# Output-projection bias in the agent-attention phase: built once and added to the residual on GpSimd instead of in each PSUM accumulation

A Trainium2 kernel in raw Bass, reviewed for correctness before it was run.

## The reference

~~~python
import numpy as np
import jax
import jax.numpy as jnp
def _softmax(x, axis=-1):
    return jax.nn.softmax(x, axis=axis)
def _gelu(x):
    return jax.nn.gelu(x, approximate=True)
def _silu(x):
    return jax.nn.silu(x)
def _sigmoid(x):
    return jax.nn.sigmoid(x)
def _layernorm(x, axis=-1, eps=1e-05):
    m = jnp.mean(x, axis=axis, keepdims=True)
    v = jnp.var(x, axis=axis, keepdims=True)
    return (x - m) / jnp.sqrt(v + eps)
def _scatter_add(tgt, idx, src, axis=0):
    return tgt.at[idx].add(src)
def _segment_sum(src, seg, n):
    return jax.ops.segment_sum(src, seg, n)
kernel_name = 'mk_conv_attn_hybrid_d2_conv_nhwc512_r4_dab20a'
def setup_inputs(seed: int=0):
    np.random.seed(seed)
    _w = jnp.asarray
    def _rec_inputs():
        import jax
        import jax.numpy as jnp
        _gk = jax.random.key(seed)
        x = -0.000125 + 0.9999 * jax.random.normal(jax.random.fold_in(_gk, 1), (32, 16, 32, 128), jnp.float32)
        return x
    x = _rec_inputs()
    def _L0_conv_setup():
        import jax, jax.numpy as jnp
        import numpy as np
        EMB = 128
        HEADS = 8
        N_AGENTS = 16
        SAMPLES = 5
        B, T = (32, 32)
        NEG = -1000000000.0
        key = jax.random.key(seed)
        ks = jax.random.split(key, 12)
        s = 1.0 / np.sqrt(EMB)
        inp = {'x': jax.random.normal(ks[0], (B, N_AGENTS, T, EMB), jnp.float32), 'coalition': jax.random.permutation(ks[1], N_AGENTS).astype(jnp.int32), 'masks': jax.random.randint(ks[2], (SAMPLES, N_AGENTS, N_AGENTS), 0, 2, jnp.int32), 'agent_temporal_mask': jnp.ones((B, T), jnp.int32), 'emb_W': jax.random.normal(ks[3], (N_AGENTS, EMB), jnp.float32), 'Wq': jax.random.uniform(ks[4], (EMB, EMB), jnp.float32, -s, s), 'bq': jnp.zeros((EMB,), jnp.float32), 'Wk': jax.random.uniform(ks[5], (EMB, EMB), jnp.float32, -s, s), 'bk': jnp.zeros((EMB,), jnp.float32), 'Wv': jax.random.uniform(ks[6], (EMB, EMB), jnp.float32, -s, s), 'bv': jnp.zeros((EMB,), jnp.float32), 'Wo': jax.random.uniform(ks[7], (EMB, EMB), jnp.float32, -s, s), 'bo': jnp.zeros((EMB,), jnp.float32)}
        return inp
    _L0_conv_all = _L0_conv_setup()
    _L0_conv_in = {k: v for k, v in _L0_conv_all.items() if k in ('coalition', 'masks', 'agent_temporal_mask', 'emb_W', 'Wq', 'bq', 'Wk', 'bk', 'Wv', 'bv', 'Wo', 'bo')}
    del _L0_conv_all
    def _L1_attn_setup():
        import jax, jax.numpy as jnp
        import numpy as np
        EPS = 1e-06
        H = 8
        def _feature_map(t):
            return jax.nn.elu(t) + 1.0
        key = jax.random.key(seed)
        ks = jax.random.split(key, 4)
        B, L, C = (4, 4096, 128)
        scale = 1.0 / np.sqrt(C)
        x = jax.random.normal(ks[0], (B, L, C), dtype=jnp.float32)
        Wq = jax.random.normal(ks[1], (C, C), dtype=jnp.float32) * scale
        Wk = jax.random.normal(ks[2], (C, C), dtype=jnp.float32) * scale
        Wv = jax.random.normal(ks[3], (C, C), dtype=jnp.float32) * scale
        bq = jnp.zeros((C,), dtype=jnp.float32)
        bk = jnp.zeros((C,), dtype=jnp.float32)
        bv = jnp.zeros((C,), dtype=jnp.float32)
        return {'x': x, 'Wq': Wq, 'bq': bq, 'Wk': Wk, 'bk': bk, 'Wv': Wv, 'bv': bv}
    _L1_attn_all = _L1_attn_setup()
    _L1_attn_in = {k: v for k, v in _L1_attn_all.items() if k in ('Wq', 'bq', 'Wk', 'bk', 'Wv', 'bv')}
    del _L1_attn_all
    def _L1_ffn_setup():
        import jax, jax.numpy as jnp
        import numpy as np
        TOP_K = 2
        def quick_gelu(x):
            return x * jax.nn.sigmoid(1.702 * x)
        key = jax.random.key(seed)
        ks = jax.random.split(key, 6)
        B, S, H, I, E = (8, 1024, 128, 256, 8)
        s_h = 1.0 / np.sqrt(H).astype(np.float32)
        s_i = 1.0 / np.sqrt(I).astype(np.float32)
        return {'hidden_states': jax.random.normal(ks[0], (B, S, H), jnp.float32), 'router_w': jax.random.normal(ks[1], (H, E), jnp.float32) * s_h, 'router_b': jnp.zeros((E,), jnp.float32), 'gate_up_proj': jax.random.normal(ks[2], (E, H, 2 * I), jnp.float32) * s_h, 'gate_up_proj_bias': jnp.zeros((E, 2 * I), jnp.float32), 'down_proj': jax.random.normal(ks[3], (E, I, H), jnp.float32) * s_i, 'down_proj_bias': jnp.zeros((E, H), jnp.float32)}
    _L1_ffn_all = _L1_ffn_setup()
    _L1_ffn_in = {k: v for k, v in _L1_ffn_all.items() if k in ('router_w', 'router_b', 'gate_up_proj', 'gate_up_proj_bias', 'down_proj', 'down_proj_bias')}
    del _L1_ffn_all
    return {'x': x, 'L0_conv_coalition': _L0_conv_in['coalition'], 'L0_conv_masks': _L0_conv_in['masks'], 'L0_conv_agent_temporal_mask': _L0_conv_in['agent_temporal_mask'], 'L0_conv_emb_W': _L0_conv_in['emb_W'], 'L0_conv_Wq': _L0_conv_in['Wq'], 'L0_conv_bq': _L0_conv_in['bq'], 'L0_conv_Wk': _L0_conv_in['Wk'], 'L0_conv_bk': _L0_conv_in['bk'], 'L0_conv_Wv': _L0_conv_in['Wv'], 'L0_conv_bv': _L0_conv_in['bv'], 'L0_conv_Wo': _L0_conv_in['Wo'], 'L0_conv_bo': _L0_conv_in['bo'], 'L1_attn_Wq': _L1_attn_in['Wq'], 'L1_attn_bq': _L1_attn_in['bq'], 'L1_attn_Wk': _L1_attn_in['Wk'], 'L1_attn_bk': _L1_attn_in['bk'], 'L1_attn_Wv': _L1_attn_in['Wv'], 'L1_attn_bv': _L1_attn_in['bv'], 'L1_ffn_router_w': _L1_ffn_in['router_w'], 'L1_ffn_router_b': _L1_ffn_in['router_b'], 'L1_ffn_gate_up_proj': _L1_ffn_in['gate_up_proj'], 'L1_ffn_gate_up_proj_bias': _L1_ffn_in['gate_up_proj_bias'], 'L1_ffn_down_proj': _L1_ffn_in['down_proj'], 'L1_ffn_down_proj_bias': _L1_ffn_in['down_proj_bias']}
def reference(x, L0_conv_coalition, L0_conv_masks, L0_conv_agent_temporal_mask, L0_conv_emb_W, L0_conv_Wq, L0_conv_bq, L0_conv_Wk, L0_conv_bk, L0_conv_Wv, L0_conv_bv, L0_conv_Wo, L0_conv_bo, L1_attn_Wq, L1_attn_bq, L1_attn_Wk, L1_attn_bk, L1_attn_Wv, L1_attn_bv, L1_ffn_router_w, L1_ffn_router_b, L1_ffn_gate_up_proj, L1_ffn_gate_up_proj_bias, L1_ffn_down_proj, L1_ffn_down_proj_bias):
    import jax
    import jax.numpy as jnp
    def _L0_conv_ref(x, coalition, masks, agent_temporal_mask, emb_W, Wq, bq, Wk, bk, Wv, bv, Wo, bo):
        import jax, jax.numpy as jnp
        import numpy as np
        EMB = 128
        HEADS = 8
        N_AGENTS = 16
        SAMPLES = 5
        B, T = (32, 32)
        NEG = -1000000000.0
        b, n_a, t, e = x.shape
        hd = e // HEADS
        xi = jnp.transpose(x, (0, 2, 1, 3)).reshape(b * t, n_a, e)
        xi = xi + emb_W[coalition][None, :, :]
        def proj(W, bias):
            y = jnp.einsum('bae,ef->baf', xi, W) + bias
            return y.reshape(b * t, n_a, HEADS, hd).transpose(0, 2, 1, 3)
        q, k, v = (proj(Wq, bq), proj(Wk, bk), proj(Wv, bv))
        scores = jnp.einsum('bhqd,bhkd->bhqk', q, k) / jnp.sqrt(jnp.float32(hd))
        eye = jnp.eye(n_a, dtype=jnp.float32)
        m = masks.astype(jnp.float32) * (1.0 - eye) + eye
        masked = jnp.where(m[:, None, None, :, :] > 0, scores[None], NEG)
        attn = jax.nn.softmax(masked, axis=-1)
        out_h = jnp.einsum('sbhqk,bhkd->bhqd', attn, v) / SAMPLES
        out = out_h.transpose(0, 2, 1, 3).reshape(b * t, n_a, e)
        out = jnp.einsum('bae,ef->baf', out, Wo) + bo
        return out.reshape(b, t, n_a, e).transpose(0, 2, 1, 3)
    def _L1_attn_ref(x, Wq, bq, Wk, bk, Wv, bv):
        import jax, jax.numpy as jnp
        import numpy as np
        EPS = 1e-06
        H = 8
        def _feature_map(t):
            return jax.nn.elu(t) + 1.0
        B, L, C = x.shape
        D = C // H
        q = (x @ Wq + bq).reshape(B, L, H, D)
        k = (x @ Wk + bk).reshape(B, L, H, D)
        v = (x @ Wv + bv).reshape(B, L, H, D)
        Q = _feature_map(q)
        K = _feature_map(k)
        S = v.shape[1]
        v_scaled = v / S
        KV = jnp.einsum('nshd,nshv->nhdv', K, v_scaled)
        Z = 1.0 / (jnp.einsum('nlhd,nhd->nlh', Q, K.sum(axis=1)) + EPS)
        out = jnp.einsum('nlhd,nhdv,nlh->nlhv', Q, KV, Z) * S
        return out.reshape(B, L, C)
    def _L1_ffn_ref(hidden_states, router_w, router_b, gate_up_proj, gate_up_proj_bias, down_proj, down_proj_bias):
        import jax, jax.numpy as jnp
        import numpy as np
        TOP_K = 2
        def quick_gelu(x):
            return x * jax.nn.sigmoid(1.702 * x)
        B, S, H = hidden_states.shape
        E = router_b.shape[0]
        x = hidden_states.reshape(-1, H)
        T = x.shape[0]
        logits = x @ router_w + router_b
        top_w, sel = jax.lax.top_k(logits, TOP_K)
        top_w = jax.nn.softmax(top_w, axis=-1)
        tok_w = jnp.zeros((T, E), x.dtype).at[jnp.arange(T)[:, None], sel].add(top_w)
        def body(acc, params):
            Wgu, bgu, Wd, bd, w_e = params
            gu = x @ Wgu + bgu
            gate, up = jnp.split(gu, 2, axis=-1)
            act = (up + 1.0) * quick_gelu(gate)
            out = act @ Wd + bd
            return (acc + out * w_e[:, None], None)
        acc0 = jnp.zeros((T, H), x.dtype)
        acc, _ = jax.lax.scan(body, acc0, (gate_up_proj, gate_up_proj_bias, down_proj, down_proj_bias, tok_w.T))
        return acc.reshape(B, S, H)
    def _gn(v, G=32, eps=1e-05):
        B_, H_, W_, C_ = v.shape
        g = v.reshape(B_, H_, W_, G, C_ // G)
        m = jnp.mean(g, axis=(1, 2, 4), keepdims=True)
        s = jnp.var(g, axis=(1, 2, 4), keepdims=True)
        return ((g - m) / jnp.sqrt(s + eps)).reshape(v.shape)
    def _ln_c(v, eps=1e-06):
        m = jnp.mean(v, axis=-1, keepdims=True)
        s = jnp.var(v, axis=-1, keepdims=True)
        return (v - m) / jnp.sqrt(s + eps)
    def _ln_t(v, eps=1e-05):
        m = jnp.mean(v, axis=-1, keepdims=True)
        s = jnp.var(v, axis=-1, keepdims=True)
        return (v - m) / jnp.sqrt(s + eps)
    def _to_tokens(v):
        B_, H_, W_, C_ = v.shape
        return v.reshape(B_, H_ * W_, C_)
    def _from_tokens(t, like):
        return t.reshape(like.shape)
    x = x + _L0_conv_ref(_gn(x), L0_conv_coalition, L0_conv_masks, L0_conv_agent_temporal_mask, L0_conv_emb_W, L0_conv_Wq, L0_conv_bq, L0_conv_Wk, L0_conv_bk, L0_conv_Wv, L0_conv_bv, L0_conv_Wo, L0_conv_bo)
    t = _to_tokens(x)
    t = t + _L1_attn_ref(_ln_t(t), L1_attn_Wq, L1_attn_bq, L1_attn_Wk, L1_attn_bk, L1_attn_Wv, L1_attn_bv)
    t = t + _L1_ffn_ref(_ln_t(t), L1_ffn_router_w, L1_ffn_router_b, L1_ffn_gate_up_proj, L1_ffn_gate_up_proj_bias, L1_ffn_down_proj, L1_ffn_down_proj_bias)
    x = _from_tokens(t, x)
    return x
_drawn_inputs = setup_inputs
def setup_inputs(seed=0):
    import zlib
    import numpy as np
    out = dict(_drawn_inputs(seed))
    spreads = {'L0_conv_bq': (0.0, 0.1),
     'L0_conv_bk': (0.0, 0.8),
     'L0_conv_bv': (0.0, 0.1),
     'L0_conv_bo': (0.0, 0.1),
     'L1_attn_bq': (0.0, 0.509),
     'L1_attn_bk': (0.0, 0.672),
     'L1_attn_bv': (0.0, 0.1),
     'L1_ffn_router_b': (0.0, 0.1),
     'L1_ffn_gate_up_proj_bias': (0.0, 0.1),
     'L1_ffn_down_proj_bias': (0.0, 0.1)}
    factors = {}
    for name, (base, spread) in spreads.items():
        noise = np.random.default_rng([zlib.crc32(name.encode()), seed]).standard_normal(out[name].shape)
        drawn = base * np.exp(spread * noise) if base else spread * noise
        out[name] = jnp.asarray(drawn.astype(out[name].dtype))
    for name, factor in factors.items():
        out[name] = (out[name] * factor).astype(out[name].dtype)
    return out
~~~

## The kernel before

This version passed the check below.

Parts that the change does not touch are left out, as marked.

~~~python
from contextlib import ExitStack
import numpy as np
import concourse.bass as bass
from concourse import mybir
F32, F16, BF16, I32 = mybir.dt.float32, mybir.dt.float16, mybir.dt.bfloat16, mybir.dt.int32
ALU = mybir.AluOpType
ACT = mybir.ActivationFunctionType
AX = mybir.AxisListType
P = 128
B, A, T, C = 32, 16, 32, 128
H, HD = 8, 16
S = 5
TILES = A * T // P
TOK = A * T
PAIRS = B // 2
GROUP = 4
WS = 64.0
QG = 1.702
GN_EPS, LN_EPS, ATT_EPS = 1e-5, 1e-5, 1e-6
TABLE_STEP = 18
E, I = 8, 256
BLOCK = 256
REGION = B * TOK + BLOCK
BLOCKS = 2 * B * TOK // BLOCK + E
TURN = 8
TURNS = BLOCKS // TURN
NOW = TURN + 2
ROW = C + 4
LN_STEPS, ROUTE_STEPS, PLACE_STEPS = 7, 22, 15
NO_SLOT = 1e6
HALF = 64
CONST = {}
def _constants():
# ... lines 34 to 46 left out
    put(0, "eye_qk", np.tile(np.eye(A), (S, 1)))
# ... lines 48 to 50 left out
    put(1, "rank_of", np.tile(float(E) - np.arange(E), (P, 8)))
    put(1, "region", np.tile(np.arange(E) * float(REGION), (P, 8)))
    put(1, "block_no", np.tile(np.arange(BLOCKS) * 1.0, (P, 1)))
# ... lines 54 to 56 left out
EARLY, LATE = _constants()
# ... lines 58 to 67 left out
def most(count, top):
    return min(count, top) if isinstance(count, int) else count
def pipelined(eng, steps, depth, unroll, work):
    def body(m, n):
        for together in work:
# ... lines 73 to 86 left out
        body(m, m)
def agent_attention(nc, cst, resid, ones16, x, coalition, masks, emb_W, Wq, bq, Wk, bk, Wv, bv, Wo, bo, consts):
    with ExitStack() as ctx:
        def sb(name, shape, dt=F32):
            return ctx.enter_context(nc.sbuf_tensor(name, shape, dt))
        def sem(name):
            return ctx.enter_context(nc.semaphore(name))
        x_tok = x.rearrange("b a (tl j) c -> b (a tl) (j c)", j=TILES)
        ident, group, block8 = const(cst, "ident"), const(cst, "group"), const(cst, "block8")
        parity, pair_of = const(cst, "parity"), const(cst, "pair_of")
        w_f = sb("w_f", [P, 4, C])
        bias0 = sb("bias0", [P, 4])
        bq_par = sb("bq_par", [P, 2])
        bk_pair = sb("bk_pair", [P, 4])
        bo_row = sb("bo_row", [1, C])
        brow = sb("brow", [1, C])
        bo_hl = sb("bo_hl", [64, TOK], F16)
        inv16 = sb("inv16", [64, P], F16)
        emb16 = sb("emb16", [A, C])
        embT = sb("embT", [P, A])
        coal = sb("coal", [A, 1], I32)
        shift = sb("shift", [P, B, A])
        gst6 = sb("gst6", [P, B, 6])
        gsum = sb("gsum", [P, 2, B])
        gmean = sb("gmean", [P, 2, B])
        gtmp = sb("gtmp", [P, 2, B])
        half = sb("half", [P, B])
        rstd = sb("rstd", [P, B])
        nmr = sb("nmr", [P, B])
        mraw = sb("mraw", [S * A, A], I32)
        mflt = sb("mflt", [S * A, A])
        mrep = sb("mrep", [S * A, H, A])
        mkq = sb("mkq", [P, S, A])
        msum = sb("msum", [P, A, HALF])
        mspread = sb("mspread", [P, A // 2, P])
        xb = sb("xb", [P, 2, TOK])
        xi = sb("xi", [P, 2, TOK])
        qm = sb("qm", [P, 2, T, 2, A])
        km = sb("km", [P, 2, T, 4, A])
        v32 = sb("v32", [P, 6, TOK])
        vm = sb("vm", [P, 2, TILES * H, 4, HD])
        sm = sb("sm", [P, 2, TOK])
        rmax = sb("rmax", [P, 2, T])
        pt = sb("pt", [P, 2, TOK])
        pm = sb("pm", [P, 2, TILES * H, 2, A])
        recip = sb("recip", [P, A // 2, 2 * TILES * H])
        o32 = sb("o32", [P, 2, TOK])
        ot32 = sb("ot32", [P, 2, TOK])
        ps = ctx.enter_context(nc.psum_tensor("ps", [P, 8, TOK], F32))
        bank_xy, bank_q, bank_k, bank_vo, bank_s, bank_t, bank_d = (ps[:, n, :] for n in range(7))
        s = Named({n: sem(n) for n in """
            consts_in weights_in masks_in coal_in emb_in r0_in r1_in r2_in r3_in r4_in r5_in r6_in r7_in x0_in x1_in
            setup_v spread_done half_set setup_pe gT_psum gst_done gvar_done gsum_done gmean_psum rstd_done
            xT_psum xi_done q_psum k_psum v_psum q0_done q1_done km_done v32_done vm_done
            s_psum rmax_done sm_done e_done et_psum et_done d_psum recip_done w_psum pm_done
            o_psum o32_done ot_psum ot32_done y_psum x1_done""".split()})
        x_in = [s.x0_in, s.x1_in]
        r_in = [s.r0_in, s.r1_in, s.r2_in, s.r3_in, s.r4_in, s.r5_in, s.r6_in, s.r7_in]
        block = ctx.enter_context(nc.Block())
        @block.sync
        def _(sp):
            sp.dma_start(cst[:], consts).then_inc(s.consts_in, 16)
            sp.dma_start(coal[:], coalition.rearrange("(a o) -> a o", o=1)).then_inc(s.coal_in, 16)
            sp.dma_start(mraw[:], masks.rearrange("s q k -> (s q) k")).then_inc(s.masks_in, 16)
            for n, w in enumerate((Wq, Wk, Wv, Wo)):
                sp.dma_start(w_f[:, n, :], w).then_inc(s.weights_in, 16)
            for n, v in enumerate((bq, bk, bv)):
                sp.dma_start(bias0[:, n:n + 1], v.rearrange("(c o) -> c o", o=1)).then_inc(s.weights_in, 16)
            sp.dma_start(bo_row[:], bo.rearrange("(o c) -> o c", o=1)).then_inc(s.weights_in, 16)
            for g, loaded in enumerate(r_in):
                part = slice(GROUP * g, GROUP * (g + 1))
                sp.dma_start(resid[:, part, :], x_tok[part].rearrange("b p c -> p b c")).then_inc(loaded, 16)
            def second_pass(m):
                for u in range(2):
                    need(sp, s.xT_psum, 2 * m + u - 1)
                    sp.dma_start(xb[:, u, :], x_tok[2 * m + u]).then_inc(x_in[u], 16)
            second_pass(0)
            with sp.Fori(1, PAIRS) as m:
                second_pass(m)
        @block.gpsimd
        def _(pool):
            g = nc.gpsimd
            g.memset(half[:], -0.5).then_inc(s.half_set, 1)
            pool.wait_ge(s.coal_in, 16)
            g.indirect_dma_start(emb16[:], None, emb_W, bass.IndirectOffsetOnAxis(ap=coal[:], axis=0)).then_inc(s.emb_in, 16)
            pool.wait_ge(s.half_set, 1)
            pool.wait_ge(s.gvar_done, 1)
            g.tensor_tensor(rstd[:], gtmp[:, 1, :], half[:], ALU.pow).then_inc(s.rstd_done, 1)
            def values(k, ring, u):
                e, slot = 2 * k + u, 2 * ring + u
                need(pool, s.v32_done, e + 1)
                need(pool, s.o_psum, e - 1)
                full = v32[:, slot, :].rearrange("p (n d) -> p n d", d=HD)
                mask = pair_of[:, 0:1].rearrange("p (n d) -> p n d", d=1).to_broadcast([P, TILES * H, HD])
                g.tensor_tensor(vm[:, u, :, 0, :], full, mask, ALU.mult)
                for n in range(1, 4):
                    ins = g.tensor_scalar(vm[:, u, :, n, :], full, pair_of[:, n:n + 1], None, ALU.mult)
                ins.then_inc(s.vm_done, 1)
            pipelined(pool, PAIRS, 4, 3, [(2, values, 0), (2, values, 1)])
        @block.scalar
        def _(act):
            a = nc.scalar
            def exp(k, ring, u):
                c = 2 * k + u
                need(act, s.sm_done, c + 1)
                a.activation(sm[:, u, :], sm[:, u, :], ACT.Exp, scale=HD ** -0.5).then_inc(s.e_done, 1)
            def et(k, ring, u):
                c = 2 * k + u
                need(act, s.et_psum, c + 1)
                need(act, s.pm_done, c - 1)
                a.activation(pt[:, u, :], bank_t, ACT.Copy).then_inc(s.et_done, 1)
            def odd_queries(k, ring):
                need(act, s.q_psum, 2 * k + 2)
                need(act, s.s_psum, 2 * k)
                for r in range(2):
                    ins = a.activation(qm[:, 1, :, r, :], bank_q.rearrange("p (t a) -> p t a", a=A), ACT.Identity,
                                       bias=bq_par[:, r:r + 1], scale=parity[:, r:r + 1])
# ... lines 204 to 217 left out
            def o(k, ring, u):
                e = 2 * k + u
                need(act, s.o_psum, e + 1)
                need(act, s.ot_psum, e - 1)
                a.activation(o32[:, u, :].rearrange("p (n h d) -> p h n d", n=4, h=H), bank_vo.rearrange("p (h n d) -> p h n d", n=4, h=H),
                             ACT.Copy, scale=1.0 / S).then_inc(s.o32_done, 1)
            def ot(k, ring, u):
                e = 2 * k + u
                need(act, s.ot_psum, e + 1)
                need(act, s.y_psum, e - 1)
                a.activation(ot32[:, u, :], bank_t, ACT.Copy).then_inc(s.ot32_done, 1)
            act.wait_ge(s.setup_v, TABLE_STEP)
            pipelined(act, PAIRS, 4, 3, [
                (1, exp, 0), (3, o, 0), (3, o, 1), (1, et, 0), (1, exp, 1), (1, et, 1), (0, v, 0), (3, ot, 0),
                (0, keys, 0), (3, ot, 1), (0, v, 1), (0, odd_queries), (0, keys, 1),
            ])
        @block.tensor
        def _(pe):
            t = nc.tensor
            def first(g):
                pe.wait_ge(r_in[g], 16)
                for b in range(GROUP * g, GROUP * (g + 1)):
                    need(pe, s.gst_done, b - 3)
                    for j in range(TILES):
                        last = t.transpose(ps[:, b % 4, j * P:(j + 1) * P], resid[:, b, j * P:(j + 1) * P], ident)
                    last.then_inc(s.gT_psum, 1)
            pe.wait_ge(s.consts_in, 16)
            first(0)
            pe.wait_ge(s.setup_v, 4)
            t.matmul(ps[:, 4, 0:S * A], mrep[:], ident[0:S * A, 0:S * A], start=True, stop=True).then_inc(s.setup_pe, 1)
            pe.wait_ge(s.emb_in, 16)
            t.transpose(ps[:, 5, 0:A], emb16[:], ident[0:A, 0:A]).then_inc(s.setup_pe, 1)
            pe.wait_ge(s.weights_in, 16 * 8)
            t.matmul(ps[0:1, 6, 0:C], bias0[:, 2:3], w_f[:, 3, :], start=True, stop=True).then_inc(s.setup_pe, 1)
            for g in range(1, B // GROUP):
                first(g)
            pe.wait_ge(s.setup_v, TABLE_STEP)
            pe.wait_ge(s.gst_done, B)
            for q in range(A):
                last = t.transpose(ps[0:HALF, q // 4, (q % 4) * P:(q % 4 + 1) * P], msum[:, q, :], ident)
            last.then_inc(s.setup_pe, 1)
            pe.wait_ge(s.gsum_done, 1)
            t.matmul(ps[:, 7, 0:2 * B], group, gsum[:].rearrange("p n b -> p (n b)"), start=True, stop=True).then_inc(s.gmean_psum, 1)
            pe.wait_ge(s.spread_done, 1)
            def xT(k, ring, u):
                b = 2 * k + u
                need(pe, x_in[u], 16 * k + 16)
                need(pe, s.xi_done, b)
                need(pe, s.x1_done, b - 6 - u)
                for j in range(TILES):
                    at = bank_xy[:, j * P:(j + 1) * P].rearrange("p (g a) -> p a g", a=A)
                    last = t.transpose(at, xb[:, u, j * P:(j + 1) * P], ident)
                last.then_inc(s.xT_psum, 1)
            def qk(k, ring, u):
                c = 2 * k + u
                need(pe, s.q1_done if u else s.q0_done, k + 1)
                need(pe, s.km_done, c + 1)
                need(pe, s.sm_done, c)
                for n in range(T // TILES):
                    for j in range(TILES):
                        at = j * (T // TILES) + n
                        last = t.matmul(bank_s[32 * j:32 * j + 32, n * 64:(n + 1) * 64], qm[:, u, at].rearrange("p r a -> p (r a)"),
                                        km[:, u, at].rearrange("p n a -> p (n a)"), start=True, stop=True)
                last.then_inc(s.s_psum, 1)
            def q_k(k, ring, u):
# ... lines 283 to 286 left out
                else:
                    need(pe, s.q1_done, k)
                t.matmul(bank_q, w_f[:, 0, :], xi[:, u, :], start=True, stop=True).then_inc(s.q_psum, 1)
                need(pe, s.km_done, b)
                t.matmul(bank_k, w_f[:, 1, :], xi[:, u, :], start=True, stop=True).then_inc(s.k_psum, 1)
            def v(k, ring, u):
                b = 2 * k + u
                need(pe, s.xi_done, b + 1)
                need(pe, s.v32_done, b)
                need(pe, s.o32_done, 2 * k - 4)
                for j in range(TILES):
                    last = t.matmul(bank_vo[:, j * P:(j + 1) * P], xi[:, u, j * P:(j + 1) * P], w_f[:, 2, :], start=True, stop=True)
                last.then_inc(s.v_psum, 1)
            def et(k, ring, u):
# ... lines 301 to 303 left out
                if u == 0:
                    need(pe, s.ot32_done, c - 4)
                for n in range(4):
                    last = t.transpose(bank_t[:, n * P:(n + 1) * P], sm[:, u, n * P:(n + 1) * P], ident)
                last.then_inc(s.et_psum, 1)
            def sums(k, ring):
# ... lines 310 to 312 left out
                for n in range(A // 2):
                    for r in range(2):
                        q, lo = r * A // 2 + n, HALF * r
                        last = t.matmul(bank_d[lo:lo + HALF, n * 64:(n + 1) * 64], msum[:, q, :], e4[:, q], start=True, stop=True)
                last.then_inc(s.d_psum, 1)
            def weights(k, ring):
                need(pe, s.recip_done, k + 1)
                need(pe, s.pm_done, 2 * k)
                for n in range(A // 2):
                    for r in range(2):
                        lo = HALF * r
                        last = t.matmul(ps[:, 6 + r, n * 64:(n + 1) * 64], mspread[lo:lo + S * 8, n, :],
                                        recip[lo:lo + S * 8, n, :], start=True, stop=True)
                last.then_inc(s.w_psum, 1)
            def pv(k, ring, u):
# ... lines 328 to 330 left out
                if u:
                    need(pe, s.o32_done, e)
                else:
                    need(pe, s.v32_done, most(e + 6, B))
                for h in range(H):
                    for j in range(TILES):
                        n = (h // 2) * 8 + j * 2 + h % 2
                        last = t.matmul(bank_vo[32 * j:32 * j + 32, h * 64:(h + 1) * 64], pm[:, u, n].rearrange("p r a -> p (r a)"),
                                        vm[:, u, j * H + h].rearrange("p n d -> p (n d)"), start=True, stop=True)
                last.then_inc(s.o_psum, 1)
            def ot(k, ring, u):
                e = 2 * k + u
                need(pe, s.o32_done, e + 1)
                need(pe, s.ot32_done, e)
                if u == 0:
                    need(pe, s.et_done, most(e + 6, B))
                for n in range(4):
                    at = bank_t.rearrange("p (j a n r) -> p n j r a", j=TILES, n=4, r=2)[:, n]
                    last = t.transpose(at, o32[:, u, n * P:(n + 1) * P], ident)
                last.then_inc(s.ot_psum, 1)
            def y(k, ring, u):
                e = 2 * k + u
                need(pe, s.ot32_done, e + 1)
                need(pe, s.x1_done, e)
                if u == 0:
                    need(pe, s.xi_done, most(e + 8, B))
                t.matmul(bank_xy, inv16[:], bo_hl[:], start=True, stop=False)
                for j in range(TILES):
                    last = t.matmul(bank_xy[:, j * P:(j + 1) * P], ot32[:, u, j * P:(j + 1) * P], w_f[:, 3, :], start=False, stop=j == TILES - 1)
                last.then_inc(s.y_psum, 1)
            pipelined(pe, PAIRS, 4, 3, [
                (1, qk, 0), (3, pv, 0), (0, xT, 0), (2, weights), (1, qk, 1), (3, pv, 1), (1, et, 0), (0, q_k, 0),
                (0, xT, 1), (1, et, 1), (0, v, 0), (3, ot, 0), (1, sums), (3, y, 0), (3, ot, 1), (0, v, 1),
                (0, q_k, 1), (3, y, 1),
            ])
        @block.vector
        def _(dve):
            v = nc.vector
            steps = [0]
            def step(ins):
                ins.then_inc(s.setup_v, 1)
                steps[0] += 1
                dve.wait_ge(s.setup_v, steps[0])
            dve.wait_ge(s.consts_in, 16)
            dve.wait_ge(s.masks_in, 16)
            step(v.memset(ones16[:], 1.0))
            step(v.tensor_scalar(mflt[:], mraw[:], 0.0, None, ALU.is_gt))
            step(v.tensor_tensor(mflt[:], mflt[:], const(cst, "eye_qk")[0:S * A, :], ALU.max))
            step(v.tensor_copy(mrep[:], mflt[:].rearrange("p (o k) -> p o k", o=1).to_broadcast([S * A, H, A])))
            step(v.memset(bo_hl[:], 0.0))
            step(v.memset(inv16[:], 1.0 / WS))
            dve.wait_ge(s.weights_in, 16 * 8)
            step(v.tensor_scalar(bq_par[:], parity, bias0[:, 0:1], None, ALU.mult))
            step(v.tensor_scalar(bk_pair[:], pair_of, bias0[:, 1:2], None, ALU.mult))
            dve.wait_ge(s.setup_pe, 1)
            step(v.tensor_copy(mkq[:].rearrange("p s q -> p (s q)"), ps[:, 4, 0:S * A]))
            for n in range(8):
                step(v.tensor_scalar(msum[:, :, n * S:(n + 1) * S], mkq[:].rearrange("p s q -> p q s"),
                                     block8[:, n:n + 1], None, ALU.mult))
            step(v.tensor_copy(msum[:, :, 8 * S:HALF], msum[:, :, 0:HALF - 8 * S]))
            assert steps[0] == TABLE_STEP
            dve.wait_ge(s.setup_pe, 2)
            step(v.tensor_copy(embT[:], ps[:, 5, 0:A]))
            dve.wait_ge(s.setup_pe, 3)
            step(v.tensor_tensor(brow[:], ps[0:1, 6, 0:C], bo_row[:], ALU.add))
            step(v.tensor_scalar(brow[:], brow[:], WS, None, ALU.mult))
            row = brow[:].rearrange("p (o c) -> p o c", o=1).to_broadcast([1, TILES, C])
            hi, lo = (bo_hl[r:r + 1, :].rearrange("p (o c) -> p o c", o=TILES) for r in (0, 32))
            step(v.tensor_copy(hi, row))
            step(v.tensor_copy(lo, row))
            step(v.tensor_tensor(brow[:], brow[:], bo_hl[0:1, 0:C], ALU.subtract))
            step(v.tensor_copy(lo, row))
            for b in range(B):
                dve.wait_ge(s.gT_psum, b + 1)
                v.bn_stats(gst6[:, b, :], ps[:, b % 4, :]).then_inc(s.gst_done, 1)
            dve.wait_ge(s.gst_done, B)
            even, dev_even, odd, dev_odd = (gst6[:, :, n] for n in (1, 2, 4, 5))
            step(v.tensor_tensor(gtmp[:, 0, :], even, even, ALU.mult))
            step(v.tensor_tensor(gtmp[:, 1, :], odd, odd, ALU.mult))
            step(v.tensor_tensor(gtmp[:, 1, :], gtmp[:, 0, :], gtmp[:, 1, :], ALU.add))
            step(v.tensor_tensor(gtmp[:, 0, :], dev_even, dev_odd, ALU.add))
            step(v.scalar_tensor_tensor(gsum[:, 1, :], gtmp[:, 0, :], 2.0 / TOK, gtmp[:, 1, :], ALU.mult, ALU.add))
            v.tensor_tensor(gsum[:, 0, :], even, odd, ALU.add).then_inc(s.gsum_done, 1)
            dve.wait_ge(s.setup_pe, 4)
            for q4 in range(4):
                lo, n = HALF * (q4 // 2), 4 * (q4 % 2)
                ins = v.tensor_copy(mspread[lo:lo + HALF, n:n + 4, :], ps[0:HALF, q4, :].rearrange("p (n c) -> p n c", n=4))
            ins.then_inc(s.spread_done, 1)
            dve.wait_ge(s.spread_done, 1)
            dve.wait_ge(s.gmean_psum, 1)
            v.tensor_copy(gmean[:].rearrange("p n b -> p (n b)"), ps[:, 7, 0:2 * B]).then_inc(s.gst_done, 1)
            dve.wait_ge(s.gst_done, B + 1)
            step(v.tensor_tensor(gtmp[:, 0, :], gmean[:, 0, :], gmean[:, 0, :], ALU.mult))
            v.scalar_tensor_tensor(gtmp[:, 1, :], gmean[:, 1, :], GN_EPS, gtmp[:, 0, :], ALU.add, ALU.subtract).then_inc(s.gvar_done, 1)
            dve.wait_ge(s.rstd_done, 1)
            step(v.scalar_tensor_tensor(nmr[:], gmean[:, 0, :], -1.0, rstd[:], ALU.mult, ALU.mult))
            step(v.tensor_tensor(shift[:], embT[:].rearrange("p (o a) -> p o a", o=1).to_broadcast([P, B, A]),
                                 nmr[:].rearrange("p (b o) -> p b o", o=1).to_broadcast([P, B, A]), ALU.add))
            def xi_(k, ring, u):
                b = 2 * k + u
                need(dve, s.xT_psum, b + 1)
                need(dve, s.v_psum, b - 1)
                v.scalar_tensor_tensor(xi[:, u, :].rearrange("p (t a) -> p t a", a=A), bank_xy.rearrange("p (t a) -> p t a", a=A),
                                       rstd[:, bass.ds(b, 1)],
                                       shift[:, bass.ds(b, 1), :].to_broadcast([P, T, A]), ALU.mult, ALU.add).then_inc(s.xi_done, 1)
            def even_queries(k, ring):
                need(dve, s.q_psum, 2 * k + 1)
                need(dve, s.s_psum, 2 * k - 1)
# ... lines 439 to 448 left out
                need(dve, s.et_psum, c - 1)
                v.tensor_tensor(sm[:, u, :].rearrange("p (n g k) -> p g n k", n=4, k=A), s3,
                                rmax[:, u, :].rearrange("p (g n o) -> p g n o", n=4, o=1).to_broadcast([P, T // 4, 4, A]), ALU.subtract).then_inc(s.sm_done, 1)
            def p(k, ring, u):
                need(dve, s.w_psum, k + 1)
                need(dve, s.o_psum, 2 * k + u - 1)
                w = ps[:, 6:8, :].rearrange("p r (n u g) -> p u g (r n)", n=A // 2, u=2)[:, u]
                e3 = pt[:, u, :].rearrange("p (g q) -> p g q", q=A)
                for r in range(2):
                    ins = v.scalar_tensor_tensor(pm[:, u, :, r, :], e3, parity[:, r:r + 1], w, ALU.mult, ALU.mult)
                ins.then_inc(s.pm_done, 1)
            def reciprocals(k, ring):
                need(dve, s.d_psum, k + 1)
                need(dve, s.w_psum, k)
                v.reciprocal(recip[:].rearrange("p n g -> p (n g)"), bank_d).then_inc(s.recip_done, 1)
            def add(k, ring, u):
                e = 2 * k + u
                need(dve, s.y_psum, e + 1)
                r = resid[:, e, :]
                v.tensor_tensor(r, bank_xy, r, ALU.add).then_inc(s.x1_done, 1)
            for loaded in r_in:
                dve.wait_ge(loaded, 16)
            pipelined(dve, PAIRS, 4, 3, [
                (1, shifted, 0), (0, xi_, 0), (2, p, 0), (1, shifted, 1), (2, p, 1), (0, xi_, 1), (0, even_queries),
                (3, add, 0), (1, reciprocals), (3, add, 1),
            ])
def chain(eng, sem, base):
    done = [0]
    def step(ins, wait=True):
        ins.then_inc(sem, 1)
        done[0] += 1
        if wait:
            eng.wait_ge(sem, base + done[0])
    return step
def woven_chain(eng, sem, base):
    done = [0]
    def step(ins, wait=True):
        ins.then_inc(sem, 1)
        done[0] += 1
# ... lines 488 to 492 left out
def token_mixer(nc, cst, resid, ones16, ident, late, ffn, rows_dram, Wq, bq, Wk, bk, Wv, bv, router_w, router_b,
# ... lines 494 to 496 left out
    with ExitStack() as ctx:
        def sb(name, shape, dt=F32):
            return ctx.enter_context(nc.sbuf_tensor(name, shape, dt))
# ... lines 500 to 536 left out
        ps = ctx.enter_context(nc.psum_tensor("m_ps", [P, 8, TOK], F32))
        bank_x, bank_q, banks_kv, bank_s, banks_o, bank_r = ps[:, 0], ps[:, 1], ps[:, 2:4], ps[:, 4], ps[:, 5:7], ps[:, 7]
        s = Named({n: ctx.enter_context(nc.semaphore("m_" + n)) for n in """
            small_in w1_in w2_in b_in set_v set_g wf_done wh_done wl_done bf_done b_zero bh_done bl_done
            stat1 stat2 pow1 pow2 norm1 xT xt_done q_psum kv_psum qe_done ke_done v_done qf_done kf_done
            s_psum kv_done o_psum mix_step add_done norm2 hi_done lo_done xT2 xt2_done lg_psum route ew_done
            rank_psum place_step place_done rows_out table late_in nobody_in""".split()})
        b1_row, b2_row = b1_hl[:].rearrange("p e i -> p (e i)"), b2_hl[:].rearrange("p e c -> p (e c)")
        block = ctx.enter_context(nc.Block())
# ... lines 546 to 567 left out
        @block.gpsimd
        def _(pool):
            g = nc.gpsimd
            g.memset(half[:], -0.5).then_inc(s.set_g, 1)
            g.memset(b1_hl[:], 0.0).then_inc(s.b_zero, 1)
            g.memset(b2_hl[:], 0.0).then_inc(s.b_zero, 1)
            pool.wait_ge(s.set_g, 1)
            def biases_low(k, ring):
                if not isinstance(k, int) or k != 2:
                    return
                pool.wait_ge(s.bh_done, 2)
                g.tensor_tensor(b1_f[:], b1_f[:], b1_row[0:1, :], ALU.subtract).then_inc(s.bl_done, 1)
                g.tensor_tensor(b2_f[:], b2_f[:], b2_row[0:1, :], ALU.subtract).then_inc(s.bl_done, 1)
            def power(k, ring, n, stat, steps, norm, pow_done):
                pool.wait_ge(stat, steps * (k + 1))
                need(pool, norm, 2 * k)
                g.tensor_tensor(stw[:, n, 5, :], stw[:, n, 4, :], half[:], ALU.pow).then_inc(pow_done, 1)
            def rows_ready(k, ring):
                pool.wait_ge(s.place_done, k + 1)
                pool.wait_ge(s.lo_done, 2 * k + 2)
                need(pool, s.rows_out, 16 * 16 * k)
            def send(k, ring, u):
                slot = 2 * ring + u
                for j in range(TILES):
                    for n in range(2):
                        g.indirect_dma_start(rows_dram, bass.IndirectOffsetOnAxis(ap=place[:, slot, j, n:n + 1], axis=0),
                                             rows[:, slot, j, :], None).then_inc(s.rows_out, 16)
            pipelined(pool, PAIRS, 6, 2, [
                (5, rows_ready), (3, power, 1, s.stat2, LN_STEPS, s.norm2, s.pow2),
                (0, power, 0, s.stat1, LN_STEPS, s.norm1, s.pow1), (0, biases_low), (5, send, 0), (5, send, 1),
            ])
            pool.wait_ge(s.rows_out, 16 * 16 * PAIRS)
        @block.scalar
        def _(act):
# ... lines 602 to 662 left out
            def ew(k, ring):
                need(act, s.route, ROUTE_STEPS * k + 13)
                a.activation(best[:, 3, :], best[:, 2, :], ACT.Exp).then_inc(s.ew_done, 1)
            pipelined(act, PAIRS, 6, 2, [
                (1, xt_, 0), (4, xt2_, 0), (1, xt_, 1), (4, xt2_, 1), (0, weights), (1, q, 0), (1, k_v, 0), (4, ew),
                (4, hi, 0), (4, hi, 1), (1, q, 1), (1, k_v, 1), (0, biases),
            ])
        @block.tensor
        def _(pe):
# ... lines 672 to 682 left out
            def q(k, ring, u):
                b = 2 * k + u
                need(pe, s.xt_done, b + 1)
                need(pe, s.qe_done, 2 * b)
                t.matmul(bank_q, wq[:], xt[:, u, :], start=True, stop=True).then_inc(s.q_psum, 1)
            def k_v(k, ring, u):
                b = 2 * k + u
                need(pe, s.xt_done, b + 1)
                need(pe, s.v_done, b)
                for n in range(2):
                    t.matmul(banks_kv[:, n], ones16[0:64, :], bkv_hl[:].rearrange("p i c -> p (i c)"), start=True, stop=False)
                    for i in range(2):
                        j = 2 * n + i
# ... lines 696 to 706 left out
            def outs(k, ring, u):
# ... lines 708 to 711 left out
                for j in range(TILES):
                    last = t.matmul(banks_o[:, j // 2, (j % 2) * 256:(j % 2) * 256 + C + H], qf[:, u, j * P:(j + 1) * P], kv[:, u, :],
                                    start=True, stop=True)
                last.then_inc(s.o_psum, 1)
            def xT2(k, ring, u):
                d = 2 * k + u
# ... lines 718 to 722 left out
            def logits(k, ring, u):
# ... lines 724 to 726 left out
                for j in range(TILES):
                    n = (u * TILES + j) * E
                    last = t.matmul(bank_x[:, n:n + E], xt2[:, u, j * P:(j + 1) * P], wr[:], start=True, stop=True)
                last.then_inc(s.lg_psum, 1)
            def ranks(k, ring):
                need(pe, s.route, ROUTE_STEPS * k + ROUTE_STEPS)
                flat = bank_x[:, 64:64 + 8 * E]
                t.matmul(flat, before16[:], oh16[:].rearrange("p n e -> p (n e)"), start=True, stop=False)
                t.matmul(flat, ones16[:], ahead16[:, 0:8, :].rearrange("p n e -> p (n e)"), start=False, stop=True).then_inc(s.rank_psum, 1)
            pipelined(pe, PAIRS, 6, 2, [
                (2, sums, 0), (2, sums, 1), (1, xT, 0), (4, xT2, 0), (2, outs, 0), (1, xT, 1), (4, xT2, 1),
                (4, logits, 0), (4, logits, 1), (1, q, 0), (1, k_v, 0), (4, ranks), (2, outs, 1), (1, q, 1),
                (1, k_v, 1),
            ])
            pe.wait_ge(s.place_done, PAIRS)
            t.matmul(bank_s[:, 0:E], ones16[:], ahead16[:, 0, :], start=True, stop=True).then_inc(s.rank_psum, 1)
        @block.vector
        def _(dve):
# ... lines 745 to 820 left out
            def mixed(k, ring, u):
# ... lines 822 to 829 left out
                step(v.tensor_tensor(mix[:].rearrange("p (j h d) -> p j h d", j=TILES, h=H),
                                     o4[:, :, 0:C].rearrange("p j (h d) -> p j h d", h=H), weight, ALU.mult))
                v.tensor_tensor(resid[:, c, :], resid[:, c, :], mix[:], ALU.add).then_inc(s.add_done, 1)
            def lo(k, ring, u):
                d, slot = 2 * k + u, 2 * ring + u
# ... lines 835 to 892 left out
            ])
            dve.wait_ge(s.rank_psum, PAIRS + 1)
            step = chain(dve, s.table, 0)
            cnt, cnti, nb, delta, cum = (ffn[n] for n in ("cnt", "cnti", "nb", "delta", "cum"))
# ... lines 897 to 928 left out
META_STEPS = 4
# ... lines 930 to 941 left out
def experts(nc, ident, ffn, rows_dram, res_dram):
    w1_hl, b1_hl, w2_hl, b2_hl = ffn["w1_hl"], ffn["b1_hl"], ffn["w2_hl"], ffn["b2_hl"]
    with ExitStack() as ctx:
        def sb(name, shape, dt=F32):
            return ctx.enter_context(nc.sbuf_tensor(name, shape, dt))
# ... lines 947 to 958 left out
        ps = ctx.enter_context(nc.psum_tensor("e_ps", [P, 8, 2 * BLOCK], F32))
        s = Named({n: ctx.enter_context(nc.semaphore("e_" + n)) for n in """
# ... lines 961 to 975 left out
        @block.gpsimd
        def _(pool):
            nc.gpsimd.memset(one[:], 0.0).then_inc(s.set_g, 1)
            pool.wait_ge(s.set_g, 1)
            def send(m):
                for i in range(4):
                    need(pool, s.held, 4 * m + i)
                    pool.wait_ge(s.y_done, 4 * m + i + 1)
                    nc.gpsimd.tensor_tensor(held[:], one[:], one[:], ALU.mult).then_inc(s.held, 1)
                    for n in range(2):
# ... lines 986 to 990 left out
            for r in r_out:
                pool.wait_ge(r, 16 * 2 * BLOCKS // 4)
        @block.tensor
        def _(pe):
# ... lines 995 to 1024 left out
            def outer(k, i, j):
# ... lines 1026 to 1028 left out
                for n in range(2):
                    o = ps[:, 6 + i % 2, n * C:(n + 1) * C]
                    t.matmul(o, ones16[:, 0:P], b2_hl[:, bass.ds(e, 1), :].rearrange("p o c -> p (o c)"), start=True, stop=False)
                    for q in range(2):
# ... lines 1033 to 1036 left out
                        last = t.matmul(o, lo, whi, start=False, stop=q == 1)
                last.then_inc(s.y_psum, 1)
            in_turns(pe, (0, xT), (1, inner), (3, outer), start=look_up)
        @block.scalar
        def _(act):
            a = nc.scalar
            def x(k, i, j):
                need(act, s.xT, k + 1)
                need(act, s.u_psum, k - 1)
                a.activation(xt[:, i % 2].rearrange("p l c -> p (l c)"), ps[:, i % 2, 0:BLOCK].bitcast(F16), ACT.Copy).then_inc(s.xt_done, 1)
            def gate(k, i, j):
                need(act, s.g_psum, k + 1)
                need(act, s.hid_done, k - 1)
                a.activation(act_g[:, i % 2], ps[:, 2 + i % 2], ACT.Silu, scale=QG / WS).then_inc(s.act_done, 1)
            def high(k, i, j):
                need(act, s.hid_done, k + 1)
# ... lines 1053 to 1064 left out
        def _(dve):
# ... lines 1066 to 1081 left out
            def gated(k, i, j):
# ... lines 1083 to 1085 left out
                need(dve, s.hh_done, k - 1)
                v.scalar_tensor_tensor(hid[:, i % 2], ps[:, 4 + i % 2], WS, act_g[:, i % 2], ALU.add, ALU.mult).then_inc(s.hid_done, 1)
            def low(k, i, j):
                need(dve, s.hh_done, k + 1)
# ... lines 1090 to 1093 left out
def combine(nc, resid, res_dram, out):
    out_tok = out.rearrange("b a (tl j) c -> b (a tl) (j c)", j=TILES)
    res_tok = res_dram.rearrange("(b p j n) c -> b p (j n c)", p=P, j=TILES, n=2)
    with ExitStack() as ctx:
        yb = ctx.enter_context(nc.sbuf_tensor("c_y", [P, 4, 2 * TOK], F32))
        s = Named({n: ctx.enter_context(nc.semaphore("c_" + n)) for n in
# ... lines 1100 to 1123 left out
        def _(act):
            with act.Fori(0, B) as b:
                act.wait_ge(s.both_done, b + 1)
                act.dma_start(out_tok[b], resid[:, b, :]).then_inc(s.out_done, 16)
            act.wait_ge(s.out_done, 16 * B)
def build(nc, t):
    rows_dram = nc.dram_tensor("rows", (E * REGION + BLOCK, ROW), F32, kind="Internal").ap()
    res_dram = nc.dram_tensor("results", (2 * B * TOK, C), F32, kind="Internal").ap()
    with ExitStack() as ctx:
        def sb(name, shape, dt=F32):
            return ctx.enter_context(nc.sbuf_tensor(name, shape, dt))
# ... lines 1135 to 1154 left out
_INS = """x L0_conv_coalition L0_conv_masks L0_conv_emb_W L0_conv_Wq L0_conv_bq L0_conv_Wk L0_conv_bk L0_conv_Wv L0_conv_bv
    L0_conv_Wo L0_conv_bo L1_attn_Wq L1_attn_bq L1_attn_Wk L1_attn_bk L1_attn_Wv L1_attn_bv L1_ffn_router_w L1_ffn_router_b
    L1_ffn_gate_up_proj L1_ffn_gate_up_proj_bias L1_ffn_down_proj L1_ffn_down_proj_bias""".split()
def kernel(**inputs):
# ... lines 1159 to 1162 left out
    for name, a in [(n, inputs[n]) for n in _INS] + [("early", EARLY), ("late", LATE)]:
        a = np.ascontiguousarray(a)
        arrays[f"in_{name}"] = a
        tensors[name] = nc.dram_tensor(f"in_{name}", a.shape, mybir.dt.from_np(a.dtype), kind="ExternalInput").ap()
    tensors["out"] = nc.dram_tensor("out_0", (B, A, T, C), F32, kind="ExternalOutput").ap()
# ... lines 1168 to 1170 left out
~~~

## The change

The combined output bias was added by an fp16 matmul that opened every output-projection accumulation, once per batch element on TensorE. This version runs that matmul once during setup, copies the result to an SBUF tile `bo_all`, and lets GpSimd add it to each residual slice while the attention for that element is still in progress. The projection then needs only its four fp32 matmuls. VectorE waits for the biased slice before it adds the projection.

~~~diff
--- before.py
+++ after.py
@@ -101,8 +101,9 @@
         bo_row = sb("bo_row", [1, C])
         brow = sb("brow", [1, C])
         bo_hl = sb("bo_hl", [64, TOK], F16)
         inv16 = sb("inv16", [64, P], F16)
+        bo_all = sb("bo_all", [P, TOK])
         emb16 = sb("emb16", [A, C])
         embT = sb("embT", [P, A])
         coal = sb("coal", [A, 1], I32)
         shift = sb("shift", [P, B, A])
@@ -138,9 +139,9 @@
             consts_in weights_in masks_in coal_in emb_in r0_in r1_in r2_in r3_in r4_in r5_in r6_in r7_in x0_in x1_in
             setup_v spread_done half_set setup_pe gT_psum gst_done gvar_done gsum_done gmean_psum rstd_done
             xT_psum xi_done q_psum k_psum v_psum q0_done q1_done km_done v32_done vm_done
             s_psum rmax_done sm_done e_done et_psum et_done d_psum recip_done w_psum pm_done
-            o_psum o32_done ot_psum ot32_done y_psum x1_done""".split()})
+            o_psum o32_done ot_psum ot32_done y_psum bo_done biased x1_done""".split()})
         x_in = [s.x0_in, s.x1_in]
         r_in = [s.r0_in, s.r1_in, s.r2_in, s.r3_in, s.r4_in, s.r5_in, s.r6_in, s.r7_in]
         block = ctx.enter_context(nc.Block())
         @block.sync
@@ -181,9 +182,14 @@
                 g.tensor_tensor(vm[:, u, :, 0, :], full, mask, ALU.mult)
                 for n in range(1, 4):
                     ins = g.tensor_scalar(vm[:, u, :, n, :], full, pair_of[:, n:n + 1], None, ALU.mult)
                 ins.then_inc(s.vm_done, 1)
-            pipelined(pool, PAIRS, 4, 3, [(2, values, 0), (2, values, 1)])
+            def biased(k, ring, u):
+                need(pool, s.biased, 2 * k + u)
+                r = resid[:, 2 * k + u, :]
+                g.tensor_tensor(r, r, bo_all[:], ALU.add).then_inc(s.biased, 1)
+            pool.wait_ge(s.bo_done, 1)
+            pipelined(pool, PAIRS, 4, 3, [(2, values, 0), (2, biased, 0), (2, values, 1), (2, biased, 1)])
         @block.scalar
         def _(act):
             a = nc.scalar
             def exp(k, ring, u):
@@ -255,8 +261,10 @@
             pe.wait_ge(s.gst_done, B)
             for q in range(A):
                 last = t.transpose(ps[0:HALF, q // 4, (q % 4) * P:(q % 4 + 1) * P], msum[:, q, :], ident)
             last.then_inc(s.setup_pe, 1)
+            pe.wait_ge(s.setup_v, TABLE_STEP + 7)
+            t.matmul(ps[:, 5, :], inv16[:], bo_hl[:], start=True, stop=True).then_inc(s.setup_pe, 1)
             pe.wait_ge(s.gsum_done, 1)
             t.matmul(ps[:, 7, 0:2 * B], group, gsum[:].rearrange("p n b -> p (n b)"), start=True, stop=True).then_inc(s.gmean_psum, 1)
             pe.wait_ge(s.spread_done, 1)
             def xT(k, ring, u):
@@ -353,11 +361,10 @@
                 need(pe, s.ot32_done, e + 1)
                 need(pe, s.x1_done, e)
                 if u == 0:
                     need(pe, s.xi_done, most(e + 8, B))
-                t.matmul(bank_xy, inv16[:], bo_hl[:], start=True, stop=False)
                 for j in range(TILES):
-                    last = t.matmul(bank_xy[:, j * P:(j + 1) * P], ot32[:, u, j * P:(j + 1) * P], w_f[:, 3, :], start=False, stop=j == TILES - 1)
+                    last = t.matmul(bank_xy[:, j * P:(j + 1) * P], ot32[:, u, j * P:(j + 1) * P], w_f[:, 3, :], start=True, stop=True)
                 last.then_inc(s.y_psum, 1)
             pipelined(pe, PAIRS, 4, 3, [
                 (1, qk, 0), (3, pv, 0), (0, xT, 0), (2, weights), (1, qk, 1), (3, pv, 1), (1, et, 0), (0, q_k, 0),
                 (0, xT, 1), (1, et, 1), (0, v, 0), (3, ot, 0), (1, sums), (3, y, 0), (3, ot, 1), (0, v, 1),
@@ -416,8 +423,10 @@
                 lo, n = HALF * (q4 // 2), 4 * (q4 % 2)
                 ins = v.tensor_copy(mspread[lo:lo + HALF, n:n + 4, :], ps[0:HALF, q4, :].rearrange("p (n c) -> p n c", n=4))
             ins.then_inc(s.spread_done, 1)
             dve.wait_ge(s.spread_done, 1)
+            dve.wait_ge(s.setup_pe, 5)
+            v.tensor_copy(bo_all[:], ps[:, 5, :]).then_inc(s.bo_done, 1)
             dve.wait_ge(s.gmean_psum, 1)
             v.tensor_copy(gmean[:].rearrange("p n b -> p (n b)"), ps[:, 7, 0:2 * B]).then_inc(s.gst_done, 1)
             dve.wait_ge(s.gst_done, B + 1)
             step(v.tensor_tensor(gtmp[:, 0, :], gmean[:, 0, :], gmean[:, 0, :], ALU.mult))
@@ -463,8 +472,9 @@
                 v.reciprocal(recip[:].rearrange("p n g -> p (n g)"), bank_d).then_inc(s.recip_done, 1)
             def add(k, ring, u):
                 e = 2 * k + u
                 need(dve, s.y_psum, e + 1)
+                need(dve, s.biased, e + 1)
                 r = resid[:, e, :]
                 v.tensor_tensor(r, bank_xy, r, ALU.add).then_inc(s.x1_done, 1)
             for loaded in r_in:
                 dve.wait_ge(loaded, 16)
~~~

## The check

The check is the build for the chip, then a run in the instruction-level simulator with its race detector on. The run must end, and the outputs must be finite and agree with the reference within bounds. The ways it can end:

A. it passes
B. a data race: two accesses to the same memory (SBUF, PSUM or DRAM) that nothing orders, a PSUM bank conflict among them
C. a semaphore race: a wait that different increments can meet, or an increment or clear that is not ordered with a wait and can change what the wait sees
D. deadlock or hang: instructions wait on each other for ever, whether the build finds the cycle, the simulator stops, or the run times out
E. NaN or inf turns up in an output or on the way
F. wrong values: finite, but they differ from the reference by more than the check allows
G. a read of memory that was never written or still holds another tile's data, or an access out of bounds
H. the build refuses the kernel: no space, an operand or instruction that the hardware rules do not allow, or a check of the builder such as low-precision accumulation
I. the chip stops the program with an error

## The review, before the run

**Bias operands on TensorE.** The new matmul reads `inv16` and `bo_hl` after `pe.wait_ge(s.setup_v, TABLE_STEP + 7)`. `TABLE_STEP` is 18. The steps that follow are `embT` 19, the two `brow` steps 20 and 21, `hi` 22, `lo` 23, the subtract 24 and the final `lo` 25. Count 25 therefore covers the last write of `bo_hl`; `inv16` is step 6.

**PSUM bank 5.**
- The earlier content, `ps[:, 5, 0:A]`, is read at step 19, before the new write.
- The new write is read by `v.tensor_copy(bo_all[:], ps[:, 5, :])` after `setup_pe` 5. The increments are mask 1, embedding 2, bias row 3, mask transposes 4 and this matmul 5.
- TensorE does not wait for `bo_done`, and bank 5 becomes `bank_t`. Its first later writer is `et`, which transposes the exponentials in `sm`.
- Those come from ScalarE after `sm_done`, and VectorE issues `sm_done` after the copy. The chain VectorE, ScalarE, TensorE closes the reuse.
- It relies on in-order completion on one engine. The passing version relies on that too: four `mspread` copies share one `spread_done`.

**Setup deadlock.** TensorE issues the fifth `setup_pe` before it waits for `gsum_done`. VectorE has passed step 25 before its `bn_stats` loop. GpSimd's `rstd` needs `gvar_done`, which VectorE issues after the `bo_all` copy. GpSimd waits for `bo_done` only after `rstd`, so there is no cycle.

**Residual load against GpSimd.** GpSimd never waits on `r_in`. TensorE does, for all eight groups, before `setup_pe` 5; VectorE waits for that count and then raises `bo_done`. The order is transitive. The passing version already depends on such a chain, because ScalarE reads `parity` after `setup_v` without waiting for `consts_in`. The group-norm transposes that read `resid` also precede `setup_pe` 5. The second pass reads `x_tok` from DRAM, so no statistic or projection sees a biased input.

**GpSimd against VectorE on `resid`.** `biased` writes slice e and raises the count to e+1. `add` waits with `need(dve, s.biased, e + 1)`. Each slice is visited once, and both sides cover 2·16 = 32 elements. `need(pool, s.biased, 2 * k + u)` asks for exactly the number already issued, so it cannot stall for ever. The Trainium skill's GPSIMD page warns that consecutive Pool instructions do not order its cores against each other. Here `biased` reads no other Pool instruction's output, since the `resid` slices differ and `bo_all` comes from VectorE.

**Steady-state deadlock.** `biased(e)` follows `values(e)` and waits only on itself. `add(e)` needs `y_psum`, which already needs the values of e through `pv`. The new wait introduces no backward dependency.

**Projection matmuls.** Four `start=True` matmuls write disjoint column blocks of `bank_xy`. As the skill's PSUM page says, starting a group clears written bits but not data. Nothing accumulates afterwards, and `v` and `qk` already use this pattern. The guards at the head of `y` still precede the first write.

**Numerics.** 1/64 is exact in fp16 and the high/low split is unchanged. Only the association moves, from r + (y + b) to (r + b) + y, an fp32 rounding difference. A near-tie in the later top-2 routing could in principle flip.

**Shapes and space.** `bo_all` is [128, 512] fp32 and is fully written; the add uses equal shapes. It costs 2 KiB per partition. The phase's listed buffers come to about 106 KiB and `resid` takes 64 KiB, against roughly 208 KiB usable by the skill's SBUF page. Whether the expert weights are live here is not visible; an estimated 34 KiB for them would leave little, but it would still fit.

**Least trusted place.** The dynamically indexed `resid[:, 2 * k + u, :]` on GpSimd deserves the least trust: it is new for that engine in this phase, and its load ordering is only transitive. VectorE uses the same expression in `add`, and the chain above holds.

Chances: A 87%, B 4%, C 1%, D 1%, E 0.5%, F 2%, G 0.5%, H 3.5%, I 0.5%.

Forecast: A

## The result

The version passed the check. It also gave the right result on a Trainium2 chip.

## Which parts matter

Each of these was run through the same check:

- the change without its part at lines 259 to 259 (from `pe.wait_ge(s.gsum_done, 1)`) of the kernel before: deadlocked ("DeadlockException: Deadlock detected! / simulate(): machine quiescent with 32 timeline(s) still parked — deadlock: /   core 0 I-10655: parked on SemWait { wait: SyncWait { sync_type: semaphore, id: 125, ant_name: Some("xT_psum"), wait_mode: sem_ge_reg, wait_value: None, wait_reg: Some("SP_tmp_78") }, receive_overhead_ns: 0 }")
- the change without its part at lines 357 to 359 (from `t.matmul(bank_xy, inv16[:], bo_hl[:], start=True, stop=False)`) of the kernel before: gave wrong values ("output 0 (32, 16, 32, 128): relative error 2.744e-01 (under 2e-2 is asked for); farthest at (19, 4, 9, 64): 2.0604538917541504 for -2.063838243484497")

## Why

The change moves one addition. The bias was added inside every projection accumulation; now it is computed once and added to `resid` by GpSimd. Two things must hold. The bias must be counted exactly once, and three engines must meet in the right order.

**Counted once.** `biased` adds `bo_all` to each `resid` slice, and `y` no longer issues `t.matmul(bank_xy, inv16[:], bo_hl[:], start=True, stop=False)`. With that edit left out, the bias enters both through `bank_xy` and through `resid`. The run gave relative error 2.744e-01 where under 2e-2 is asked for. How the extra bias grows through the later normalisation and routing is not shown.

With the old opener gone, each projection matmul has `start=True`. Each writes its own 128 columns of `bank_xy` and overwrites them. The Trainium skill's PSUM page says that a starting matmul clears written bits but not data, so the earlier column blocks survive.

**The fifth setup count.** In code order VectorE waits at `dve.wait_ge(s.setup_pe, 5)`, before it copies `gmean`. On TensorE the only fifth increment of `setup_pe` is on the new bias matmul, placed before `pe.wait_ge(s.gsum_done, 1)`. With that part left out the count stays at 4 and VectorE stops there.

GpSimd is then held at `gvar_done`, which VectorE issues later, and no `xi_` runs. TensorE's `xT` for b = 1 needs `xi_done`, so `xT_psum` cannot pass 1. The sync engine, in `second_pass(1)` with u = 1, needs `xT_psum` at 2·1 + 1 − 1 = 2. The tool's line names a register-valued wait on `xT_psum`, which fits this trace. It is a late symptom; the missing increment is the cause.

In the full change TensorE reaches the matmul without needing anything VectorE does after that wait. It needs `setup_v` 25, which VectorE passes before its `bn_stats` loop.

**Bias operands.** `TABLE_STEP + 7` is 25, the step that writes the final `lo` row of `bo_hl`. TensorE's earlier `pe.wait_ge(s.gst_done, B)` already comes after that step, because VectorE waits for step 25 before its first `bn_stats`. By reading, the `setup_v` wait repeats an order that is there without it (not run).

**Bank 5.** `embT` reads the earlier content at step 19, before 25. VectorE reads the bias after `setup_pe` 5. The bank later becomes `bank_t`; TensorE gets there only through values that VectorE produces after the copy, such as `xi_done` and `sm_done`. A wait for 4 in place of 5 would let the copy run beside the matmul (not run).

**`resid`.** TensorE waits for all eight loads before its fifth `setup_pe`. VectorE waits for that count and raises `bo_done`, and GpSimd waits for `bo_done`. So GpSimd cannot touch a slice whose load is in flight. `need(dve, s.biased, e + 1)` then orders GpSimd's write of slice e before VectorE's `add`. Both sides count to 32. Without that wait, nothing shown would order the two engines on an odd slice e, since `y_psum` follows `values` of e but `biased` of e is issued after it (not run).

**Numerics.** r + (y + b) became (r + b) + y, which differs only in fp32 rounding. The check accepted it.

**Not settled.** No run left out the `setup_v` wait alone, `need(dve, s.biased, e + 1)`, the `bo_done` wait or `need(pool, s.biased, 2 * k + u)`. Whether each is strictly needed rests on reading the code. No timing was shown, so whether the change is faster is also open.

## On a chip

This version also gave the right result on a Trainium2 chip, as the stated result says, so nothing failed there in that run. A simulator pass alone would leave real engine timing open: the skill's GPSIMD page says consecutive Pool instructions do not hold the eight cores together, though here `biased` reads no other Pool instruction's output. One correct run on a chip does not cover every timing.

## The review in hindsight

The forecast of A was right. The deciding step was the count of `setup_pe`: "The increments are mask 1, embedding 2, bias row 3, mask transposes 4 and this matmul 5." The run without the new matmul confirms that VectorE's wait depends on that fifth increment.

The review also noted that the fifth increment is issued before TensorE waits for `gsum_done`. VectorE raises `gsum_done` before it waits for 5, so that wait could not have closed a cycle in either order.

On numerics it wrote "Only the association moves, from r + (y + b) to (r + b) + y". That holds because the old opener was removed in the same change; the run that kept it gave wrong values.

The space estimate was hedged over lines not shown, and the build accepted the extra tile. Its distrust of the transitive load ordering was reasonable and was closed by the chain through `bo_done`. The runs show no real flaw in the argument.

## What to carry to other kernels

When a term moves from one place of a computation to another, check that the old place is removed in the same change; here keeping both gave wrong values with no other complaint. When a wait is raised to a new count, find the one increment that brings the count there, and check that its engine reaches it without needing anything the waiter does after that wait. In a deadlock report, trace back from the parked wait that is named, since it can be far from the missing increment.
